# A change to a kernel

A Trainium2 kernel in raw Bass. Each change is traced through the code before it is run; then its result is given, and at the end why.

## The inputs

The reference program's inputs, by name, type and shape:

~~~text
L0_attn_a_x: float32 [8, 512, 1024]
L0_attn_a_wq_w: float32 [1024, 1024]
L0_attn_a_wq_b: float32 [1024]
L0_attn_a_wk_w: float32 [32, 1024]
L0_attn_a_wk_b: float32 [32]
L0_attn_a_wv_w: float32 [32, 1024]
L0_attn_a_wv_b: float32 [32]
L0_attn_a_wo_w: float32 [1024, 1024]
L0_attn_a_wo_b: float32 [1024]
L0_attn_b_w_down: float32 [128, 1024]
L0_attn_b_b_down: float32 [128]
L0_attn_b_w_up: float32 [1024, 128]
L0_attn_b_b_up: float32 [1024]
L0_attn_b_gate1: float32 []
L0_attn_b_hy_in_w: float32 [552, 128]
L0_attn_b_hy_conv_w: float32 [288, 1, 7]
L0_attn_b_hy_conv_b: float32 [288]
L0_attn_b_hy_dt_bias: float32 [4]
L0_attn_b_hy_A_log: float32 [4]
L0_attn_b_hy_D: float32 [4]
L0_attn_b_hy_fcD_w: float32 [4, 256]
L0_attn_b_hy_norm_w: float32 [256]
L0_attn_b_hy_out_w: float32 [128, 256]
L0_ffn_W_base: float32 [1024, 1024]
L0_ffn_b_base: float32 [1024]
L0_ffn_enc0: float32 [32, 1024]
L0_ffn_enc1: float32 [8, 1024]
L0_ffn_coefs0: float32 [3, 1024, 32]
L0_ffn_coefs1: float32 [3, 1024, 8]
L0_ffn_mask0: bool [3, 1024, 32]
L0_ffn_mask1: bool [3, 1024, 8]
~~~

## The kernel

This version passes the check below. Parts that the changes do not touch are left out, as marked.

~~~python
from contextlib import ExitStack
import concourse.bass as bass
from concourse import mybir
P = 128
EPS = 1e-5
ALU = mybir.AluOpType
ACT = mybir.ActivationFunctionType
AX = mybir.AxisListType
F32 = mybir.dt.float32
F32R = mybir.dt.float32r
BF16 = mybir.dt.bfloat16
U8 = mybir.dt.uint8
def attention_program(nc, x, wq_t, wkv_t, wo_t, bq, bkv, kv_scale, bo, ident, ident_b, causal_b, wq_split, x1):
    BATCH, T, D = x.shape
    HEAD = wkv_t.shape[1] // 4
    TILES, CH = T // P, D // P
    GROUPS, GH = D // P, P // HEAD
    HALF = 512
    KROWS = 3 * HEAD
    FIT = [min(GH, TILES // (i + 1)) for i in range(TILES)]
    IN_GROUP = [(i, range(j, j + FIT[i])) for i in range(TILES) for j in range(0, GH, FIT[i])]
    PER_GROUP = len(IN_GROUP)
    UNITS = GROUPS * PER_GROUP
    S_RING, P_RING, T_RING, STAT = 3, 3, 2, 8
    T_LAG, AV_LAG = 2, 3
    KV, PROJ, XT0 = 2, 3, 4
    Q_UNITS = 4
    INV_AT, SPREAD_AT, COPY_AT, SCALE_AT, HIGH_AT, LOW_AT = 2, 8, 9, 9, 10, 10
    def unit(u):
        i, heads = IN_GROUP[u % PER_GROUP]
        return u // PER_GROUP, i, heads, (i + 1) * P
    def finishing(s, at):
        return s // PER_GROUP - 1 if s >= PER_GROUP and s % PER_GROUP == at else None
    with ExitStack() as ctx:
        def sb(name, shape, dt=F32):
            return ctx.enter_context(nc.sbuf_tensor(name, shape, dt))
        def sem(name):
            return ctx.enter_context(nc.semaphore(name))
        wo_hi, wo_lo = sb("wo_hi", [P, CH, D], F32R), sb("wo_lo", [P, CH, D], F32R)
        wkv_hi, wkv_lo = sb("wkv_hi", [P, CH, P], F32R), sb("wkv_lo", [P, CH, P], F32R)
        wq_hi, wq_lo = sb("wq_hi", [P, CH, P], F32R), sb("wq_lo", [P, CH, P], F32R)
        x_ring = sb("x_ring", [P, 2, D])
        r_ring = sb("r_ring", [P, 2, D])
        xn_hi, xn_lo = sb("xn_hi", [P, CH, T], F32R), sb("xn_lo", [P, CH, T], F32R)
        at_hi, at_lo = sb("at_hi", [P, CH, T], F32R), sb("at_lo", [P, CH, T], F32R)
        q_stack = sb("q_stack", [KROWS, 2, GH, T], F32R)
        k_stack = sb("k_stack", [KROWS, T], F32R)
        v_pad = sb("v_pad", [P, TILES, 7 * HEAD])
        probs = sb("probs", [P, P_RING, T])
        probs_t = sb("probs_t", [P, T_RING, T])
        neg_max = sb("neg_max", [P, STAT, GH])
        den, inv_den = sb("den", [P, 2, TILES, GH]), sb("inv_den", [P, 2, TILES, GH])
        inv_rows, att = sb("inv_rows", [P, T]), sb("att", [P, T])
        stats, mean_var = sb("stats", [P, 2, 2, 6]), sb("mean_var", [P, 2, 2])
        var_eps, inv_std, neg_half = sb("var_eps", [P, 2]), sb("inv_std", [P, 2]), sb("neg_half", [P, 1])
        bo_rows = sb("bo_rows", [P, D])
        bq_sb, bkv_sb, kvs_sb, bkv_scaled = sb("bq_sb", [P, CH]), sb("bkv_sb", [P, 1]), sb("kvs_sb", [P, 1]), sb("bkv_scaled", [P, 1])
        ident_sb, identb_sb, causal_sb = sb("ident_sb", [P, P]), sb("identb_sb", [P, P], BF16), sb("causal_sb", [P, P], BF16)
        ps = ctx.enter_context(nc.psum_tensor("ps_attn", [P, 8, HALF], F32))
        params_in, stage_in, stage_used, staged_hi, staged_lo = (sem("params_in"), [sem("stage_in_0"), sem("stage_in_1")], sem("stage_used"),
                                                                 sem("staged_hi"), sem("staged_lo"))
        wq_out, setup_done, bkv_ready = sem("wq_out"), sem("setup_done"), sem("bkv_ready")
        DMA = 16
        staged = [(wkv_t.rearrange("(c p) m -> p c m", p=P), wkv_hi[:, :, :], wkv_lo[:, :, :])]
        for w in (wq_t, wo_t):
            staged += [(w[c * P:(c + 1) * P, :], wo_hi[:, c, :], wo_lo[:, c, :]) for c in range(CH)]
        WQ_STAGED = 1 + CH
        def stage(n):
            s = r_ring[:, n % 2, :]
            return s.rearrange("p (c m) -> p c m", c=CH) if n == 0 else s
        with nc.Block() as block:
            @block.sync
            def _(sp):
                params = [(ident_sb[:, :], ident), (identb_sb[:, :], ident_b), (causal_sb[:, :], causal_b),
                          (bo_rows[:, :], bo), (bq_sb[:, :], bq), (bkv_sb[:, :], bkv), (kvs_sb[:, :], kv_scale)]
                for dst, src in params:
                    sp.dma_start(dst, src).then_inc(params_in, DMA)
                for n, (src, _, _) in enumerate(staged):
                    if n >= 2:
                        sp.wait_ge(staged_lo, n - 1)
                    sp.dma_start(stage(n), src).then_inc(stage_in[n % 2], DMA)
                    if n == WQ_STAGED - 1:
                        sp.wait_ge(staged_lo, WQ_STAGED)
                        for c in range(CH):
                            for part, w in ((0, wo_hi), (1, wo_lo)):
                                sp.dma_start(wq_split[part, :, :, c, :].rearrange("g p m -> p g m"),
                                             w[:, c, :].bitcast(F32).rearrange("p (g m) -> p g m", g=GROUPS)).then_inc(wq_out, DMA)
                        sp.wait_ge(wq_out, 2 * CH * DMA)
            @block.gpsimd
            def _(pool):
                nc.gpsimd.memset(neg_half[:, :], -0.5).then_inc(setup_done, 1)
                nc.gpsimd.memset(v_pad[:, :, :], 0.0).then_inc(setup_done, 1)
                pool.wait_ge(params_in, 7 * DMA)
                nc.gpsimd.tensor_tensor(bkv_scaled[:, :], bkv_sb[:, :], kvs_sb[:, :], ALU.mult).then_inc(bkv_ready, 1)
                pool.wait_ge(setup_done, 2)
            @block.scalar
            def _(act):
                for n, (_, hi, _) in enumerate(staged):
                    act.wait_ge(stage_in[n % 2], DMA * (n // 2 + 1))
                    if n == WQ_STAGED:
                        act.wait_ge(wq_out, 2 * CH * DMA)
                    nc.scalar.copy(hi, stage(n)).then_inc(staged_hi, 1)
                act.wait_ge(bkv_ready, 1)
                act.wait_ge(params_in, 7 * DMA)
            @block.vector
            def _(dve):
                for n, (_, hi, lo) in enumerate(staged):
                    dve.wait_ge(staged_hi, n + 1)
                    nc.vector.tensor_tensor(lo, stage(n), hi.bitcast(F32), ALU.subtract).then_inc(staged_lo, 1)
                dve.wait_ge(setup_done, 2)
                dve.wait_ge(params_in, 7 * DMA)
            @block.tensor
            def _(pe):
                pe.wait_ge(params_in, 7 * DMA)
                pe.wait_ge(staged_lo, len(staged))
        row_sems = []
        def row_sem(name):
            row_sems.append(sem(name))
            return row_sems[-1]
        x_in, stats_done, mv_done, eps_done, std_done, xn_done = ([row_sem("x_in_0"), row_sem("x_in_1")], row_sem("stats_done"), row_sem("mv_done"),
                                                                  row_sem("eps_done"), row_sem("std_done"), row_sem("xn_done"))
        xt_ready, xhi_done, xlo_done = row_sem("xt_ready"), row_sem("xhi_done"), row_sem("xlo_done")
        kv_ready, kv_done, khi_done, k_done, vt_ready, v_done = (row_sem("kv_ready"), row_sem("kv_done"), row_sem("khi_done"),
                                                                 row_sem("k_done"), row_sem("vt_ready"), row_sem("v_done"))
        wq_in, q_ready, qhi_done, qlo_done, qre_in = (row_sem("wq_in"), row_sem("q_ready"), row_sem("qhi_done"), row_sem("qlo_done"),
                                                        row_sem("qre_in"))
        s_ready, max_done, exp_done, inv_done, wide_done, spread_ready, spread_done, att_done = (
            row_sem("s_ready"), row_sem("max_done"), row_sem("exp_done"), row_sem("inv_done"), row_sem("wide_done"), row_sem("spread_ready"),
            row_sem("spread_done"), row_sem("att_done"))
        pt_ready, pt_done, av_done, ohi_done, olo_done = (row_sem("pt_ready"), row_sem("pt_done"), row_sem("av_done"),
                                                          row_sem("ohi_done"), row_sem("olo_done"))
        r_in, r_bias, y_ready, y_used, x1_done, x1_out = ([row_sem("r_in_0"), row_sem("r_in_1")], row_sem("r_bias"), row_sem("y_ready"), row_sem("y_used"),
                                                          row_sem("x1_done"), [row_sem("x1_out_0"), row_sem("x1_out_1")])
        def row(b, nxt):
            def q_count(g):
                return g if b is not None else g - GROUPS + 1
            def wq_count(g):
                return g - 1 if b is not None else g - GROUPS + 1
            with nc.Block(no_gpsimd_drain=True) as block:
                @block.sync
                def _(sp):
                    def load_x(t):
                        if t >= 2:
                            sp.wait_ge(xt_ready, 2 * (t - 1))
                        sp.dma_start(x_ring[:, t % 2, :], x[nxt, t * P:(t + 1) * P, :]).then_inc(x_in[t % 2], DMA)
                    def load_wq(g):
                        if b is not None or g > GROUPS:
                            sp.wait_ge(q_ready, q_count(g - 1))
                        for part, w in ((0, wq_hi), (1, wq_lo)):
                            sp.dma_start(w[:, :, :].bitcast(F32), wq_split[part, g % GROUPS]).then_inc(wq_in, DMA)
                    def q_repeat(g):
                        sp.wait_ge(qhi_done, q_count(g) * GH)
                        if 2 <= g < GROUPS:
                            sp.wait_ge(s_ready, (g - 1) * PER_GROUP)
                        sp.dma_start(q_stack[2 * HEAD:3 * HEAD, g % 2, :, :].bitcast(F32),
                                     q_stack[0:HEAD, g % 2, :, :].bitcast(F32)).then_inc(qre_in, DMA)
                    def load_r(t):
                        if t >= 2:
                            sp.wait_ge(x1_out[t % 2], (t // 2) * DMA)
                        sp.dma_start(r_ring[:, t % 2, :], x[b, t * P:(t + 1) * P, :]).then_inc(r_in[t % 2], DMA)
                    def store(t):
                        sp.wait_ge(x1_done, t + 1)
                        sp.dma_start(x1[b, t * P:(t + 1) * P, :], r_ring[:, t % 2, :]).then_inc(x1_out[t % 2], DMA)
                    if nxt is not None:
                        load_x(0)
                        load_x(1)
                    if b is not None:
# ... lines 168 to 195 left out
                def _(pool):
                    def inv_sqrt(t):
                        pool.wait_ge(mv_done, t + 1)
                        nc.gpsimd.tensor_scalar(var_eps[:, t % 2:t % 2 + 1], mean_var[:, t % 2, 1:2], EPS, None,
                                                ALU.add).then_inc(eps_done, 1)
                        pool.wait_ge(eps_done, t + 1)
                        nc.gpsimd.tensor_tensor(inv_std[:, t % 2:t % 2 + 1], var_eps[:, t % 2:t % 2 + 1], neg_half[:, :],
                                                ALU.pow).then_inc(std_done, 1)
                    def widen(g):
                        pool.wait_ge(inv_done, g + 1)
                        if g:
                            pool.wait_ge(olo_done, g)
                        nc.gpsimd.tensor_copy(att[:, :].rearrange("p (i j d) -> p i j d", i=TILES, j=GH),
                                              inv_den[:, g % 2, :, :, None].to_broadcast([P, TILES, GH, HEAD])).then_inc(wide_done, 1)
                    def add_bias(t):
                        pool.wait_ge(r_in[t % 2], (t // 2 + 1) * DMA)
                        nc.gpsimd.tensor_tensor(r_ring[:, t % 2, :], r_ring[:, t % 2, :], bo_rows[:, :],
                                                ALU.add).then_inc(r_bias, 1)
                    if b is not None:
                        add_bias(0)
                        add_bias(1)
                        for g in range(GROUPS - 1):
                            widen(g)
                    if nxt is not None:
                        inv_sqrt(0)
                        inv_sqrt(1)
                    if b is not None:
                        widen(GROUPS - 1)
                    if nxt is not None:
                        inv_sqrt(2)
                        inv_sqrt(3)
                    if b is not None:
                        add_bias(2)
                        add_bias(3)
                @block.scalar
                def _(act):
                    def q_high(g, j):
                        if j == 0:
                            act.wait_ge(q_ready, q_count(g))
                            if 2 <= g < GROUPS:
                                act.wait_ge(s_ready, (g - 1) * PER_GROUP)
                        rows = slice(j * HEAD, (j + 1) * HEAD)
                        nc.scalar.activation(q_stack[0:HEAD, g % 2, j, :], ps[rows, PROJ, :], ACT.Identity,
                                             bias=bq_sb[rows, g % GROUPS:g % GROUPS + 1]).then_inc(qhi_done, 1)
                    def finish_copy(g):
                        act.wait_ge(spread_ready, g + 1)
                        if g:
                            act.wait_ge(att_done, g)
                        nc.scalar.copy(inv_rows[:, :], ps[:, PROJ, :]).then_inc(spread_done, 1)
                    def finish_high(g):
                        act.wait_ge(att_done, g + 1)
                        nc.scalar.copy(at_hi[:, g, :], att[:, :]).then_inc(ohi_done, 1)
                    def x_high(t):
                        for h in range(2):
                            act.wait_ge(xt_ready, 2 * t + h + 1)
                            nc.scalar.copy(xn_hi[:, 4 * h:4 * h + 4, t * P:(t + 1) * P],
                                           ps[:, XT0 + h, :].rearrange("p (c t) -> p c t", t=P)).then_inc(xhi_done, 1)
                    if b is not None:
                        for s in range(UNITS):
                            g, i, heads, n = unit(s)
                            if s % PER_GROUP == 0 and g >= 2:
                                act.wait_ge(inv_done, g - 1)
                            act.wait_ge(max_done, s + 1)
                            if s >= P_RING:
                                act.wait_ge(pt_ready, s - P_RING + 1)
                            for m, j in enumerate(heads):
                                exp = nc.scalar.activation(probs[:, s % P_RING, m * n:(m + 1) * n],
                                                           ps[:, s % S_RING, m * n:(m + 1) * n], ACT.Exp,
                                                           bias=neg_max[:, s % STAT, m:m + 1], accum_out=den[:, g % 2, i, j:j + 1])
                            exp.then_inc(exp_done, 1)
                            if g + 1 < GROUPS and 0 <= s % PER_GROUP - Q_UNITS < GH:
                                q_high(g + 1, s % PER_GROUP - Q_UNITS)
                            if (done := finishing(s, COPY_AT)) is not None:
                                finish_copy(done)
                            if (done := finishing(s, HIGH_AT)) is not None:
                                finish_high(done)
                    if nxt is not None:
                        x_high(0)
                    if b is not None:
                        finish_copy(GROUPS - 1)
                    if nxt is not None:
                        x_high(1)
                    if b is not None:
                        finish_high(GROUPS - 1)
                    if nxt is not None:
                        x_high(2)
                        x_high(3)
                        act.wait_ge(kv_ready, 1)
                        if b is not None:
                            act.wait_ge(olo_done, GROUPS)
                        nc.scalar.activation(att[:, :], ps[:, KV, :], ACT.Identity, bias=bkv_scaled[:, :],
                                             scale=kvs_sb[:, :]).then_inc(kv_done, 1)
                        for j in range(GH):
                            q_high(GROUPS, j)
                @block.vector
                def _(dve):
                    def q_low(g, j):
                        dve.wait_ge(qhi_done, (q_count(g) - 1) * GH + j + 1)
                        rows = slice(j * HEAD, (j + 1) * HEAD)
                        nc.vector.scalar_tensor_tensor(q_stack[HEAD:2 * HEAD, g % 2, j, :], ps[rows, PROJ, :],
                                                       bq_sb[rows, g % GROUPS:g % GROUPS + 1],
                                                       q_stack[0:HEAD, g % 2, j, :].bitcast(F32), ALU.add, ALU.subtract
                                                       ).then_inc(qlo_done, 1)
                    def finish_inverse(g):
                        dve.wait_ge(exp_done, (g + 1) * PER_GROUP)
                        if g >= 2:
                            dve.wait_ge(wide_done, g - 1)
                        nc.vector.reciprocal(inv_den[:, g % 2, :, :], den[:, g % 2, :, :]).then_inc(inv_done, 1)
                    def finish_scale(g):
                        dve.wait_ge(av_done, (g + 1) * PER_GROUP)
                        dve.wait_ge(spread_done, g + 1)
                        if g:
                            dve.wait_ge(olo_done, g)
                        nc.vector.tensor_tensor(att[:, :], ps[:, 6 + g % 2, :], inv_rows[:, :], ALU.mult).then_inc(att_done, 1)
                    def finish_low(g):
                        dve.wait_ge(ohi_done, g + 1)
                        nc.vector.tensor_tensor(at_lo[:, g, :], att[:, :], at_hi[:, g, :].bitcast(F32),
                                                ALU.subtract).then_inc(olo_done, 1)
                    def moments(t):
                        dve.wait_ge(x_in[t % 2], (t // 2 + 1) * DMA)
                        for h in range(2):
                            nc.vector.bn_stats(stats[:, t % 2, h, :], x_ring[:, t % 2, h * HALF:(h + 1) * HALF]).then_inc(stats_done, 1)
                        dve.wait_ge(stats_done, (t + 1) * 2)
                        nc.vector.bn_aggr(mean_var[:, t % 2, :], stats[:, t % 2, :, :]).then_inc(mv_done, 1)
                    def normalise(t):
                        dve.wait_ge(mv_done, t + 1)
                        dve.wait_ge(std_done, t + 1)
                        nc.vector.tensor_scalar(x_ring[:, t % 2, :], x_ring[:, t % 2, :], mean_var[:, t % 2, 0:1],
                                                inv_std[:, t % 2:t % 2 + 1], ALU.subtract, ALU.mult).then_inc(xn_done, 1)
                    def x_low(t):
                        for h in range(2):
                            dve.wait_ge(xhi_done, 2 * t + h + 1)
                            cols = (slice(None), slice(4 * h, 4 * h + 4), slice(t * P, (t + 1) * P))
                            nc.vector.tensor_tensor(xn_lo[cols], ps[:, XT0 + h, :].rearrange("p (c t) -> p c t", t=P),
                                                    xn_hi[cols].bitcast(F32), ALU.subtract).then_inc(xlo_done, 1)
                    def add_residual(t):
                        dve.wait_ge(r_bias, t + 1)
                        for h in range(2):
                            dve.wait_ge(y_ready, 2 * t + h + 1)
                            half = r_ring[:, t % 2, h * HALF:(h + 1) * HALF]
                            add = nc.vector.tensor_tensor(half, ps[:, h, :], half, ALU.add)
                            if h == 0:
                                add.then_inc(y_used, 1)
                            else:
                                add.then_inc(x1_done, 1)
                    if b is not None:
                        for s in range(UNITS + AV_LAG):
                            if s >= AV_LAG:
                                u = s - AV_LAG
                                _, _, heads, n = unit(u)
                                dve.wait_ge(pt_ready, u + 1)
                                if u >= T_RING:
                                    dve.wait_ge(av_done, u - T_RING + 1)
                                cols = slice(0, n * len(heads))
                                nc.vector.tensor_copy(probs_t[:, u % T_RING, cols], ps[:, 4 + u % T_RING, cols]).then_inc(pt_done, 1)
                            if s < UNITS:
                                g, i, heads, n = unit(s)
                                dve.wait_ge(s_ready, s + 1)
                                nc.vector.tensor_reduce(neg_max[:, s % STAT, 0:len(heads)],
                                                        ps[:, s % S_RING, 0:n * len(heads)].rearrange("p (j k) -> p j k", k=n),
                                                        AX.X, ALU.max, negate=True).then_inc(max_done, 1)
                                if g + 1 < GROUPS and 0 <= s % PER_GROUP - Q_UNITS < GH:
                                    q_low(g + 1, s % PER_GROUP - Q_UNITS)
                                if (done := finishing(s, INV_AT)) is not None:
                                    finish_inverse(done)
                                if (done := finishing(s, SCALE_AT)) is not None:
                                    finish_scale(done)
                                if (done := finishing(s, LOW_AT)) is not None:
                                    finish_low(done)
                                if nxt is not None and s // PER_GROUP == GROUPS - 1 and s % PER_GROUP in (3, 4, 5, 6):
                                    tile, part = divmod(s % PER_GROUP - 3, 2)
                                    (normalise if part else moments)(tile)
                        finish_inverse(GROUPS - 1)
                    elif nxt is not None:
                        for t in range(2):
                            moments(t)
                            normalise(t)
                    if nxt is not None:
                        x_low(0)
                        x_low(1)
                    if b is not None:
                        finish_scale(GROUPS - 1)
                        finish_low(GROUPS - 1)
                    if nxt is not None:
                        for t in (2, 3):
                            moments(t)
                            normalise(t)
                    if b is not None:
                        add_residual(0)
                    if nxt is not None:
                        x_low(2)
                    if b is not None:
                        add_residual(1)
                    if nxt is not None:
                        x_low(3)
                        dve.wait_ge(kv_done, 1)
                        nc.vector.tensor_copy(k_stack[:, :], att[0:KROWS, :]).then_inc(khi_done, 1)
                        dve.wait_ge(khi_done, 1)
                        low = slice(2 * HEAD, 3 * HEAD)
                        nc.vector.tensor_tensor(k_stack[low, :], att[low, :], k_stack[low, :].bitcast(F32),
                                                ALU.subtract).then_inc(k_done, 1)
                        dve.wait_ge(vt_ready, 1)
                        nc.vector.tensor_copy(v_pad[:, :, (GH - 1) * HEAD:GH * HEAD],
                                              ps[:, KV, 0:TILES * HEAD].rearrange("p (k d) -> p k d", d=HEAD)).then_inc(v_done, 1)
                        for j in range(GH):
                            q_low(GROUPS, j)
                        dve.wait_ge(k_done, 1)
                        dve.wait_ge(v_done, 1)
                    if b is not None:
                        add_residual(2)
                        add_residual(3)
                @block.tensor
                def _(pe):
                    def split_product(out, a_hi, a_lo, b_hi, b_lo, first, last):
                        nc.tensor.matmul(out, a_hi, b_hi, start=first, stop=False)
                        nc.tensor.matmul(out, a_lo, b_hi, start=False, stop=False)
                        return nc.tensor.matmul(out, a_hi, b_lo, start=False, stop=last)
                    def q_part(g, chunks):
                        for c in chunks:
                            if c == 0:
                                if wq_count(g):
                                    pe.wait_ge(wq_in, wq_count(g) * 2 * DMA)
                            mm = split_product(ps[:, PROJ, :], wq_hi[:, c, :], wq_lo[:, c, :], xn_hi[:, c, :], xn_lo[:, c, :],
                                               c == 0, c == CH - 1)
                            if c == CH - 1:
                                mm.then_inc(q_ready, 1)
                    def finish_spread(g):
                        pe.wait_ge(wide_done, g + 1)
                        pe.wait_ge(qlo_done, min(g + 2, GROUPS - 1) * GH)
                        if g:
                            pe.wait_ge(spread_done, g)
                        for i in range(TILES):
                            mm = nc.tensor.matmul(ps[:, PROJ, i * P:(i + 1) * P], att[:, i * P:(i + 1) * P], ident_sb[:, :],
                                                  start=True, stop=True)
                        mm.then_inc(spread_ready, 1)
                    def transposes(t):
                        pe.wait_ge(xn_done, t + 1)
                        for h in range(2):
                            if t:
                                pe.wait_ge(xlo_done, 2 * (t - 1) + h + 1)
                            for c in range(4):
                                mm = nc.tensor.transpose(ps[:, XT0 + h, c * P:(c + 1) * P],
                                                         x_ring[:, t % 2, (4 * h + c) * P:(4 * h + c + 1) * P], ident_sb[:, :])
                            mm.then_inc(xt_ready, 1)
                    def output(t):
                        for h in range(2):
                            if t:
                                if h:
                                    pe.wait_ge(x1_done, t)
                                else:
                                    pe.wait_ge(y_used, t)
                            for c in range(CH):
                                if t == 0 and h == 0 and c >= CH - 2:
                                    pe.wait_ge(olo_done, c + 1)
                                tok = slice(t * P, (t + 1) * P)
                                out = slice(h * HALF, (h + 1) * HALF)
                                mm = split_product(ps[:, h, :], at_hi[:, c, tok], at_lo[:, c, tok], wo_hi[:, c, out],
                                                   wo_lo[:, c, out], c == 0, c == CH - 1)
                            mm.then_inc(y_ready, 1)
                    if b is not None:
                        for s in range(UNITS + AV_LAG):
                            if s < UNITS:
                                g, i, heads, n = unit(s)
                                if s % PER_GROUP == 0 and g:
                                    pe.wait_ge(qlo_done, g * GH)
                                    pe.wait_ge(qre_in, g * DMA)
                                if s >= S_RING:
                                    pe.wait_ge(exp_done, s - S_RING + 1)
                                for m, j in enumerate(heads):
                                    cols = ps[:, s % S_RING, m * n:(m + 1) * n]
                                    nc.tensor.matmul(cols, q_stack[:, g % 2, j, i * P:(i + 1) * P], k_stack[:, 0:n],
                                                     start=True, stop=False)
                                    mm = nc.tensor.matmul(cols[:, n - P:n], identb_sb[:, :], causal_sb[:, :], start=False, stop=True)
                                mm.then_inc(s_ready, 1)
                                q_unit = s % PER_GROUP
                                if q_unit < Q_UNITS and g + 1 < GROUPS:
                                    if q_unit == 0 and g:
                                        pe.wait_ge(qlo_done, g * GH)
                                        if g >= 2:
                                            pe.wait_ge(spread_done, g - 1)
                                    q_part(g + 1, range(q_unit * CH // Q_UNITS, (q_unit + 1) * CH // Q_UNITS))
                                if (done := finishing(s, SPREAD_AT)) is not None:
                                    finish_spread(done)
                            if T_LAG <= s < UNITS + T_LAG:
                                u = s - T_LAG
                                g, i, heads, n = unit(u)
                                pe.wait_ge(exp_done, u + 1)
                                if u >= T_RING:
                                    pe.wait_ge(pt_done, u - T_RING + 1)
                                for k in range(n * len(heads) // P):
                                    mm = nc.tensor.transpose(ps[:, 4 + u % T_RING, k * P:(k + 1) * P],
                                                             probs[:, u % P_RING, k * P:(k + 1) * P], ident_sb[:, :])
                                mm.then_inc(pt_ready, 1)
                            if s >= AV_LAG:
                                u = s - AV_LAG
                                g, i, heads, n = unit(u)
                                pe.wait_ge(pt_done, u + 1)
                                if u % PER_GROUP == 0 and g >= 2:
                                    pe.wait_ge(att_done, g - 1)
                                for m, j in enumerate(heads):
                                    for k in range(i + 1):
                                        lead = (GH - 1 - j) * HEAD
                                        cols = slice(m * n + k * P, m * n + (k + 1) * P)
                                        mm = nc.tensor.matmul(ps[:, 6 + g % 2, i * P:(i + 1) * P], v_pad[:, k, lead:lead + P],
                                                              probs_t[:, u % T_RING, cols],
                                                              start=(j == 0 and k == 0), stop=(j == GH - 1 and k == i))
                                mm.then_inc(av_done, 1)
                    if nxt is not None:
# ... lines 504 to 537 left out
def mixer_program(nc, x1, w, c, out):
    L, T, D = x1.shape
    PB = P // L
    TILES = 4
    STEPS = T // (PB * TILES)
    CH = D // P
    HALF = 512
    COLS = TILES * P
    DM = 128
    DIN, NH, DST, TAPS = 2 * DM, 4, 16, 7
    HD = DIN // NH
    C_ROW = 32
    RANK = w["enc"].shape[0]
    EXPERTS = w["coefs"].shape[2]
    SCALING = 0.5
    SP_STEPS = 13
    DMA = 16
    NORMS = [(1, 0), (1, 1), (2, 0), (1, 2), (2, 1), (1, 3), (2, 2), (2, 3), (3, 0), (3, 1), (3, 2), (3, 3)]
    KIND2 = [e for e, (k, _) in enumerate(NORMS) if k == 2]
    GEMMS = [e for e, (k, _) in enumerate(NORMS) if k != 2]
    Y0, XT0, DOWN, UP0 = 0, 2, 4, 5
    with ExitStack() as ctx:
        def sb(name, shape, dt=F32):
            return ctx.enter_context(nc.sbuf_tensor("m_" + name, shape, dt))
        def sem(name):
            return ctx.enter_context(nc.semaphore("m_" + name))
# ... lines 564 to 597 left out
        ps = ctx.enter_context(nc.psum_tensor("ps_mixer", [P, 8, HALF], F32))
        PARAMS = (len(names) + len(con) + 3) * DMA
# ... lines 600 to 604 left out
        def stage(n):
            return xs[:, n % 2, :]
        with nc.Block() as block:
# ... lines 608 to 627 left out
            def _(pool):
                nc.gpsimd.memset(neg_half[:, :], -0.5).then_inc(setup, 1)
                nc.gpsimd.memset(cb_fw[:, :, :], 0.0).then_inc(setup, 1)
                nc.gpsimd.memset(cb_bw[:, :, :], 0.0).then_inc(setup, 1)
                pool.wait_ge(setup, 3)
            @block.scalar
            def _(act):
                act.wait_ge(params_in, PARAMS)
                nc.scalar.activation(alpha[:, :], par["gate"][:, :], ACT.Exp, scale=-1.0).then_inc(gate_exp, 1)
                nc.scalar.activation(a_row[:, :], par["a_log"][:, :], ACT.Exp).then_inc(a_exp, 1)
                for n in range(CH + 1):
                    act.wait_ge(sum_done, n + 1)
                    if n < CH:
                        nc.scalar.copy(w_hi[:, n, :], xn[:, n % 2, :]).then_inc(whi_done, 1)
                    else:
                        nc.scalar.copy(wd_hi[:, :, :], xn[:, n % 2, :].rearrange("p (c m) -> p c m", c=CH)).then_inc(whi_done, 1)
# ... lines 644 to 687 left out
            def _(pe):
# ... lines 689 to 699 left out
                for n in range(CH):
                    if n >= 2:
                        pe.wait_ge(sum_done, n - 1)
                    for h in range(2):
                        nc.tensor.matmul(ps[:, 2 + 2 * (n % 2) + h, :], enc[:, n * P:(n + 1) * P],
                                         basis[:, h * HALF:(h + 1) * HALF], start=True, stop=True).then_inc(delta_ready, 1)
        step_sems = []
        def step_sem(name):
            step_sems.append(sem(name))
            return step_sems[-1]
# ... lines 710 to 733 left out
        with nc.Fori(0, STEPS) as i:
            with nc.Block(no_gpsimd_drain=True) as block:
                @block.sync
                def _(sp):
                    for t in range(TILES):
                        sp.dma_start(xs[:, t, :], x1_v[i, t]).then_inc(x_in[t], DMA)
                    for t in range(TILES):
                        sp.wait_ge(y_added, 2 * (TILES + t + 1))
                        sp.dma_start(out_v[i, t], xs[:, t, :]).then_inc(out_sent, DMA)
                    sp.wait_ge(out_sent, TILES * DMA)
                @block.gpsimd
                def _(pool):
                    def inv_sqrt(e):
                        pool.wait_ge(mv_done, e + 1)
                        s = slice(e % 2, e % 2 + 1)
                        nc.gpsimd.tensor_scalar(var_eps[:, s], mean_var[:, e % 2, 1:2], EPS, None, ALU.add).then_inc(eps_done, 1)
                        pool.wait_ge(eps_done, e + 1)
                        nc.gpsimd.tensor_tensor(inv_std[:, s], var_eps[:, s], neg_half[:, 0:1], ALU.pow).then_inc(std_done, 1)
                    def post(e):
                        kind, t = NORMS[e]
                        pool.wait_ge(xn_done, e + 1)
                        if kind == 2:
                            nc.gpsimd.tensor_tensor(xs[:, t, :], xs[:, t, :], xn[:, e % 2, :], ALU.add).then_inc(up_bias, 1)
                            pool.wait_ge(up_bias, KIND2.index(e) + 1)
                        b = par["up_b"] if kind == 2 else par["base_b"]
                        nc.gpsimd.tensor_tensor(xs[:, t, :], xs[:, t, :], b[:, :], ALU.add).then_inc(post_done, 1)
                    def softplus(q):
                        step = [SP_STEPS * q]
                        def then(op):
                            op.then_inc(sp_step, 1)
                            step[0] += 1
                            pool.wait_ge(sp_step, step[0])
# ... lines 766 to 774 left out
                    def hydra_inv_std(q):
                        pool.wait_ge(sq_done, TILES * (q + 1))
                        nc.gpsimd.tensor_scalar(y_std[:, :], sum_sq[:, :], 1.0 / DIN, EPS, ALU.mult, ALU.add).then_inc(ystd_done, 1)
                        pool.wait_ge(ystd_done, q + 1)
                        nc.gpsimd.tensor_tensor(y_inv[:, :], y_std[:, :], neg_half[:, :], ALU.pow).then_inc(yinv_done, 1)
                    first = [e for e in range(len(NORMS)) if NORMS[e][0] != 3]
                    for e in first:
                        inv_sqrt(e)
# ... lines 783 to 787 left out
                    for q in range(2):
                        softplus(q)
                        hydra_inv_std(q)
                    for e in range(len(first), len(NORMS)):
                        inv_sqrt(e)
                        if e > len(first):
                            post(e - 1)
                    post(len(NORMS) - 1)
                @block.scalar
                def _(act):
                    def x_high(e):
                        for h in range(2):
                            act.wait_ge(xt_ready, 2 * e + h + 1)
                            nc.scalar.copy(xt_hi[:, e % 2, 4 * h:4 * h + 4, :],
                                           ps[:, XT0 + h, :].rearrange("p (c t) -> p c t", t=P)).then_inc(xhi_done, 1)
                    def gelu(e):
                        t = NORMS[e][1]
                        act.wait_ge(down_ready, KIND2.index(e) + 1)
                        nc.scalar.activation(h_mid[:, t * P:(t + 1) * P], ps[:, DOWN, 0:P], ACT.Gelu,
                                             bias=par["down_b"][:, :]).then_inc(h_done, 1)
                    def hydra(q):
# ... lines 809 to 837 left out
                        if q == 0:
                            act.wait_ge(o_ready, 1)
                            nc.scalar.copy(h_next[:, :], ps[:, 6, :]).then_inc(h_new, 1)
                    first = [e for e in range(len(NORMS)) if NORMS[e][0] != 3]
                    for e in range(0, len(first), 2):
                        x_high(e)
                        x_high(e + 1)
# ... lines 845 to 848 left out
                    hydra(1)
                    for e in range(len(first), len(NORMS)):
                        x_high(e)
                @block.vector
                def _(dve):
# ... lines 854 to 872 left out
                    def x_low(e):
                        for h in range(2):
                            dve.wait_ge(xhi_done, 2 * e + h + 1)
                            part = (slice(None), e % 2, slice(4 * h, 4 * h + 4), slice(None))
                            nc.vector.tensor_tensor(xt_lo[part], ps[:, XT0 + h, :].rearrange("p (c t) -> p c t", t=P),
                                                    xt_hi[part].bitcast(F32), ALU.subtract).then_inc(xlo_done, 1)
                    def add(e):
                        t, g = NORMS[e][1], GEMMS.index(e)
                        dve.wait_ge(post_done, e + 1)
                        for h in range(2):
                            dve.wait_ge(y_ready, 2 * g + h + 1)
                            half = xs[:, t, h * HALF:(h + 1) * HALF]
                            nc.vector.tensor_tensor(half, ps[:, Y0 + h, :], half, ALU.add).then_inc(y_added, 1)
                    def add_up(t):
                        dve.wait_ge(post_done, KIND2[t] + 1)
                        for h in range(2):
                            dve.wait_ge(up_ready, 2 * t + h + 1)
                            half = xs[:, t, h * HALF:(h + 1) * HALF]
                            nc.vector.tensor_tensor(half, ps[:, UP0 + h, :], half, ALU.add).then_inc(up_added, 1)
                    def hydra(q):
# ... lines 893 to 916 left out
                        dve.wait_ge(sp_done, q + 1)
                        nc.vector.tensor_scalar(dt_raw[:, :, :], dt_raw[:, :, :], 0.0, None, ALU.max).then_inc(dt_step, 1)
                        dve.wait_ge(dt_step, 4 * q + 2)
                        nc.vector.scalar_tensor_tensor(dt[:, :, :], sp_log[:, :, :], 2.0, dt_raw[:, :, :], ALU.mult,
# ... lines 921 to 964 left out
                        def mix(t):
                            if t >= 2:
                                dve.wait_ge(ym_ready, TILES * q + t - 1)
                            nc.vector.tensor_tensor(
                                mixer[:, t % 2, :, :].rearrange("p h (l b) -> p h l b", b=PB),
                                cb[:, t, :].rearrange("p (l b) -> p l b", b=PB)[:, None, :, :].to_broadcast([P, NH, L, PB]),
                                weight[:, t, :, :, None].to_broadcast([P, NH, L, PB]), ALU.mult).then_inc(mixer_done, 1)
                        def gate(t):
                            dve.wait_ge(ym_ready, TILES * q + t + 1)
                            if t == 0:
                                dve.wait_ge(z_done, 2 * (q + 1))
                            nc.vector.tensor_tensor(yz[:, t, :], ps[:, 6 + t % 2, 0:DIN], z_gate[:, t, :], ALU.mult).then_inc(yz_done, 1)
# ... lines 977 to 1018 left out
                def _(pe):
                    def transposes(e):
                        pe.wait_ge(xn_done, e + 1)
                        for h in range(2):
                            if e:
                                pe.wait_ge(xlo_done, 2 * (e - 1) + h + 1)
                            for k in range(4):
                                mm = nc.tensor.transpose(ps[:, XT0 + h, k * P:(k + 1) * P],
                                                         xn[:, e % 2, (4 * h + k) * P:(4 * h + k + 1) * P], con["ident"][:, :])
                            mm.then_inc(xt_ready, 1)
                    def split_product(out, a_hi, a_lo, b_hi, b_lo, first, last):
                        nc.tensor.matmul(out, a_hi, b_hi, start=first, stop=False)
                        nc.tensor.matmul(out, a_lo, b_hi, start=False, stop=False)
                        return nc.tensor.matmul(out, a_hi, b_lo, start=False, stop=last)
                    def gemm(e):
                        g, s = GEMMS.index(e), e % 2
                        pe.wait_ge(xlo_done, 2 * (e + 1))
                        for h in range(2):
                            if g:
                                pe.wait_ge(y_added, 2 * (g - 1) + h + 1)
                            cols = slice(h * HALF, (h + 1) * HALF)
                            for k in range(CH):
                                mm = split_product(ps[:, Y0 + h, :], xt_hi[:, s, k, :], xt_lo[:, s, k, :], w_hi[:, k, cols],
                                                   w_lo[:, k, cols], k == 0, k == CH - 1)
                            mm.then_inc(y_ready, 1)
                    def down(e):
                        s, n = e % 2, KIND2.index(e)
                        pe.wait_ge(xlo_done, 2 * (e + 1))
                        if n:
                            pe.wait_ge(h_done, n)
                        for k in range(CH):
                            mm = split_product(ps[:, DOWN, 0:P], wd_hi[:, k, :], wd_lo[:, k, :], xt_hi[:, s, k, :],
                                               xt_lo[:, s, k, :], k == 0, k == CH - 1)
                        mm.then_inc(down_ready, 1)
                    def up(t):
                        for h in range(2):
                            if t:
                                pe.wait_ge(up_added, 2 * (t - 1) + h + 1)
                            nc.tensor.matmul(ps[:, UP0 + h, :], h_out[:, t * P:(t + 1) * P], par["up_t"][:, h * HALF:(h + 1) * HALF],
                                             start=True, stop=True).then_inc(up_ready, 1)
                    def hydra(q):
                        h = h_mid if q == 0 else h_next
                        if q == 0:
                            pe.wait_ge(h_done, TILES)
                        else:
                            pe.wait_ge(h_new, 1)
                        nc.tensor.matmul(ps[:, 4, :], par["wx_t"][:, 0:P], h[:, :], start=True, stop=True).then_inc(xbc_ready, 1)
                        nc.tensor.matmul(ps[:, 5, :], par["wx_t"][:, P:2 * P], h[:, :], start=True, stop=True).then_inc(xbc_ready, 1)
                        nc.tensor.matmul(ps[0:C_ROW + DST, 6, :], par["wbc_t"][:, :], h[:, :], start=True, stop=True).then_inc(xbc_ready, 1)
                        for t in range(TILES):
                            nc.tensor.matmul(ps[:, 7, t * 2 * NH:(t + 1) * 2 * NH], h[:, t * P:(t + 1) * P], par["wdt_t"][:, :],
                                             start=True, stop=True).then_inc(dt_ready, 1)
                        taps = 3 * (TAPS - 1) * q + 3 * (TAPS - 2)
                        for k in range(2):
                            pe.wait_ge(taps_done, taps + k + 1)
                            for t in range(2 * k, 2 * k + 2):
                                mm = nc.tensor.matmul(ps[:, 4 + k, (t % 2) * DIN:(t % 2 + 1) * DIN], h[:, t * P:(t + 1) * P],
                                                      par["wz_t"][:, :], start=True, stop=True)
                            mm.then_inc(z_ready, 1)
                        pe.wait_ge(xf_done, 2 * (q + 1))
# ... lines 1079 to 1090 left out
                        for t in range(TILES):
                            cols = slice(t * P, (t + 1) * P)
                            mm = nc.tensor.matmul(ps[:, 4, cols], b_feat[:, cols], c_feat[:, cols], start=True, stop=True)
                        mm.then_inc(cb_ready, 1)
                        pe.wait_ge(z_done, 2 * q + 2)
# ... lines 1096 to 1100 left out
                        for d, between in ((0, "later"), (1, "earlier")):
                            n = TILES * NH * L
                            mm = nc.tensor.matmul(ps[:, 5, d * n:(d + 1) * n], con[between][:, :],
                                                  dt_reach[:, :, d * NH:(d + 1) * NH, :].rearrange("p t h l -> p t (h l)"),
                                                  start=True, stop=True)
                        mm.then_inc(decay_ready, 1)
                        pe.wait_ge(xtok_done, 2 * (q + 1))
                        for t in range(TILES):
# ... lines 1109 to 1111 left out
                            for n in range(NH):
                                cols = slice(n * HD, (n + 1) * HD)
                                mm = nc.tensor.matmul(ps[:, 6 + t % 2, cols], mixer[:, t % 2, n, :], x_tok[:, t, cols],
                                                      start=True, stop=True)
                            mm.then_inc(ym_ready, 1)
                        pe.wait_ge(w_done, q + 1)
# ... lines 1118 to 1151 left out
def inverse_transform(n):
    import numpy as np
    k = np.arange(n)
    out = np.empty((n, n))
    out[0] = 1.0 / np.sqrt(n)
    for f in range(1, (n - 1) // 2 + 1):
        angle = 2.0 * np.pi * ((f * k) % n) / n
        out[2 * f - 1] = np.sqrt(2.0 / n) * np.cos(angle)
        out[2 * f] = np.sqrt(2.0 / n) * np.sin(angle)
    if n % 2 == 0:
        out[n - 1] = np.where(k % 2 == 0, 1.0, -1.0) / np.sqrt(n)
    return out.astype(np.float32)
def kernel(**inputs):
# ... lines 1165 to 1170 left out
    a = {n: np.asarray(v) for n, v in inputs.items()}
    att = {n[len("L0_attn_a_"):]: v for n, v in a.items() if n.startswith("L0_attn_a_")}
    hyd = {n[len("L0_attn_b_"):]: v for n, v in a.items() if n.startswith("L0_attn_b_")}
    ffn = {n[len("L0_ffn_"):]: v for n, v in a.items() if n.startswith("L0_ffn_")}
    x = att["x"]
    L, T, D = x.shape
    head = att["wk_w"].shape[0]
    PB = P // L
    NH, DIN = hyd["hy_fcD_w"].shape
    DM = hyd["w_down"].shape[0]
    DST = (hyd["hy_in_w"].shape[0] - 2 * DIN - 2 * NH) // 2
    TAPS = hyd["hy_conv_w"].shape[2]
    C_ROW = 32
    def rows(v, n=P):
        return np.broadcast_to(v.reshape(1, -1), (n, v.size))
    def chunks(m):
        return m.reshape(-1, P, m.shape[1]).transpose(1, 0, 2)
    def bc_rows(m):
        out = np.zeros((C_ROW + DST,) + m.shape[1:], m.dtype)
        out[:DST], out[C_ROW:] = m[:DST], m[DST:]
        return out
    def conv_rows(m):
        out = np.zeros((P, 3, m.shape[1]), m.dtype)
        out[:, 0], out[:, 1], out[:C_ROW + DST, 2] = m[:P], m[P:2 * P], bc_rows(m[DIN:])
        return out
# ... lines 1196 to 1231 left out
    def declare(group, prefix):
        aps = {}
        for n, v in group.items():
            v = arrays[prefix + n] = np.ascontiguousarray(v)
            aps[n] = nc.dram_tensor(prefix + n, v.shape, mb.dt.from_np(v.dtype), kind="ExternalInput").ap()
        return aps
    at, mx, cn = declare(attn, "in_a_"), declare(mix, "in_m_"), declare(consts, "in_c_")
    out = nc.dram_tensor("out_0", x.shape, F32, kind="ExternalOutput").ap()
    wq_split = nc.dram_tensor("wq_split", (2, D // P, P, D // P, P), F32).ap()
    x1 = nc.dram_tensor("x1", x.shape, F32).ap()
# ... lines 1242 to 1247 left out
~~~

## The check

Each version is built for the chip and then run in the instruction-level simulator with its race detector on. The run must end, and the outputs must be finite and agree with the reference within bounds. A version can fail by a data race, a semaphore race, a deadlock, NaN or inf, wrong values, a read of memory that it has not written, or a refusal by the build. The simulator fills memory that was never written with NaN and refuses most reads of bytes that still belong to an earlier tile.

## Change 1, to the kernel above

~~~diff
--- before.py
+++ after.py
@@ -339,9 +339,15 @@
                             else:
                                 add.then_inc(x1_done, 1)
                     if b is not None:
-                        for s in range(UNITS + AV_LAG):
-                            if s >= AV_LAG:
-                                u = s - AV_LAG
+                        for s in range(UNITS + T_LAG):
+                            if s < UNITS:
+                                g, i, heads, n = unit(s)
+                                dve.wait_ge(s_ready, s + 1)
+                                nc.vector.tensor_reduce(neg_max[:, s % STAT, 0:len(heads)],
+                                                        ps[:, s % S_RING, 0:n * len(heads)].rearrange("p (j k) -> p j k", k=n),
+                                                        AX.X, ALU.max, negate=True).then_inc(max_done, 1)
+                            if s >= T_LAG:
+                                u = s - T_LAG
                                 _, _, heads, n = unit(u)
                                 dve.wait_ge(pt_ready, u + 1)
                                 if u >= T_RING:
@@ -349,13 +355,8 @@
                                 cols = slice(0, n * len(heads))
                                 nc.vector.tensor_copy(probs_t[:, u % T_RING, cols], ps[:, 4 + u % T_RING, cols]).then_inc(pt_done, 1)
                             if s < UNITS:
-                                g, i, heads, n = unit(s)
-                                dve.wait_ge(s_ready, s + 1)
-                                nc.vector.tensor_reduce(neg_max[:, s % STAT, 0:len(heads)],
-                                                        ps[:, s % S_RING, 0:n * len(heads)].rearrange("p (j k) -> p j k", k=n),
-                                                        AX.X, ALU.max, negate=True).then_inc(max_done, 1)
-                                if g + 1 < GROUPS and 0 <= s % PER_GROUP - Q_UNITS < GH:
-                                    q_low(g + 1, s % PER_GROUP - Q_UNITS)
+                                if g + 1 < GROUPS and 0 <= s % PER_GROUP - Q_UNITS - 1 < GH:
+                                    q_low(g + 1, s % PER_GROUP - Q_UNITS - 1)
                                 if (done := finishing(s, INV_AT)) is not None:
                                     finish_inverse(done)
                                 if (done := finishing(s, SCALE_AT)) is not None:
~~~

### Trace

1. Hunks in order.
 - The DVE loop runs `range(UNITS + T_LAG)` instead of `UNITS + AV_LAG`.
 - The `tensor_reduce` into `neg_max` (reads `ps` banks 0-2, waits `s_ready`, increments `max_done`) moves to the top of the trip.
 - The copy of PSUM banks 4-5 into `probs_t` (waits `pt_ready` and `av_done`, increments `pt_done`) now takes `u = s - T_LAG` and follows the reduce.
 - `q_low` (reads bank 3, writes `q_stack`, increments `qlo_done`) moves from `s % PER_GROUP` = Q_UNITS + j to Q_UNITS + 1 + j.

2. Sizes. `v_pad` is 7*HEAD wide and is sliced `lead:lead + P` with lead up to (GH-1)*HEAD, so GH = 4 and HEAD = 32. Four tiles give TILES = 4. FIT = 4, 2, 1, 1, so a group has 1 + 2 + 4 + 4 = 11 units. Two 512-wide halves give D = 1024, so CH = GROUPS = 8 and UNITS = 88.

3. Does the shorter loop drop a copy? The last trip is s = 89, u = 87 = UNITS - 1. The first is s = 2, u = 0. All 88 copies remain, so `pt_done` still reaches 88.

4. Names: the copy branch rebinds `heads` and `n` but not `g`. The later `q_low(g + 1, ...)` still uses the `g` from `unit(s)`, and the reduce has already consumed its own `heads` and `n`. No wrong index arises.

5. Is the copy ordered with PE on ordinary trips? On trip 5, DVE copies u = 3. It waits for `pt_ready` >= 4, given by PE's transposes of unit 3 on PE trip 5, and `av_done` >= 2, given by PE trip 4. PE trip 5 puts `s_ready` = 6 before the transposes, so DVE's reduce can run first. The transposes need `exp_done` >= 4 and `pt_done` >= 2, both from earlier trips. The AV matmul needs `pt_done` >= 3, from DVE trip 4. This progresses, but DVE trip s now depends on a PE instruction late in PE trip s.

6. Can anything that PE awaits before those transposes come from later in the same DVE trip? The candidates are PE's waits inside `if s < UNITS`. At s = 11, `qlo_done` >= 4 is needed; `q_low(1, 3)` runs on DVE trip 8, so this one is satisfied. The wait `exp_done` >= s - 2 concerns unit s - 3, whose maximum came earlier. The remaining candidate is `finish_spread` at SPREAD_AT = 8.

7. First meeting: s = 19, since 19 // 11 = 1, 19 % 11 = 8 and `finishing` returns 0. PE issues scores 19 (`s_ready` = 20), then in `finish_spread(0)` executes `pe.wait_ge(qlo_done, min(g + 2, GROUPS - 1) * GH)`, which is 8. Only afterwards does it reach `u = s - T_LAG` = 17, whose transposes raise `pt_ready` to 18.

8. Which trip supplies the eighth `qlo_done`? `q_low(1, 0..3)` ran on DVE trips 5-8, giving 4. `q_low(2, j)` runs at 19 % 11 - 5 = 3 for j = 3, so j = 0, 1, 2 ran on trips 16, 17, 18, giving 7. The eighth is on DVE trip 19, after the copy. That copy has u = 17 and executes `dve.wait_ge(pt_ready, u + 1)`, 18. PE has transposed units 0 to 16, so `pt_ready` is 17.

9. Can another increment break the circle? `qlo_done` is raised only in `q_low`. In a row with b set, `q_count(1)` is 1 and `q_low` waits on `(q_count(g) - 1) * GH + j + 1`, so row counts start at zero; the reset itself lies in omitted lines. `pt_ready` is raised only by PE's transposes. Each queue meets its waits in program order, so PE cannot jump to the transposes and DVE cannot jump to `q_low`. ACT adds nothing: `exp` 19 can run, then trip 20 waits for `max_done` >= 21.

10. In the former order, `q_low(2, 3)` fell on DVE trip 18, whose copy was u = 15, transposed on PE trip 17. The eighth increment therefore arrived without PE trip 19. Both the later `q_low` position and the earlier copy are needed for the cycle.

11. Other places: `finish_inverse(0)` on trip 13 waits `exp_done` >= 11, and units 0-10 are past by then. ACT's `q_high(2, 3)` on trip 18 precedes `q_low(2, 3)`. Bank 3 stays guarded by the same `qlo_done` waits. No race was found in the moved copy, since it keeps both its waits.

12. Forecast: PE holds at `qlo_done` >= 8 with 7 present, and DVE holds at `pt_ready` >= 18 with 17 present, on every schedule, in the first row with b set. Nothing earlier fails. A deadlock is expected.

Verdict before the run: it deadlocks (chance of passing: 3 in 100).

### Result

The version deadlocked.

~~~text
DeadlockException: Deadlock detected!
simulate(): machine quiescent with 21 timeline(s) still parked — deadlock:
  Core 0: DVE waits for PE, PE waits for DVE.
  The program has branches, so an instruction said to be still to come may never run.
  Core 0: DVE is stuck at I-1164 (EventSemaphore, just before kernel.py:356): pt_ready (Sem138) is 17 and must be >= 18. PE I-1745 (Matmult, kernel.py:487) adds 1 on each pass of its loop, and PE is stuck in that loop at I-2005; 175 more instructions would add to it.
  Core 0: PE is stuck at I-2005 (Matmult, kernel.py:429): qlo_done (Sem128) is 7 and must be >= 8. DVE I-1081 (TensorScalarPtr, kernel.py:295) adds 1 on each pass of its loop, and DVE is stuck in that loop at I-1164; 59 more instructions would add to it.
  Core 0: PL is stuck at I-603 (EventSemaphore, just before kernel.py:208): inv_done (Sem133) is 1 and must be >= 2. DVE I-1129 (Reciprocal, kernel.py:303) adds 1 on each pass of its loop, and DVE is stuck in that loop at I-1164; 15 more instructions would add to it.
  Core 0: ACT is stuck at I-724 (EventSemaphore, just before kernel.py:262): max_done (Sem131) is 20 and must be >= 21. DVE I-1059 (TensorReduce, kernel.py:346) adds 1 on each pass of 
~~~

## Trying a fix

Steps 7 and 8 already found this fault: PE holds in finish_spread(0) at qlo_done 7 of 8, DVE at pt_ready 17 of 18 before q_low(2, 3). PL and ACT follow; ACT's message line is cut. The repair must put q_low ahead of the copy, keeping its later trip and T_LAG.

~~~diff
--- before.py
+++ after.py
@@ -347,4 +347,6 @@
                                                         ps[:, s % S_RING, 0:n * len(heads)].rearrange("p (j k) -> p j k", k=n),
                                                         AX.X, ALU.max, negate=True).then_inc(max_done, 1)
+                                if g + 1 < GROUPS and 0 <= s % PER_GROUP - Q_UNITS - 1 < GH:
+                                    q_low(g + 1, s % PER_GROUP - Q_UNITS - 1)
                             if s >= T_LAG:
                                 u = s - T_LAG
@@ -356,6 +358,4 @@
                                 nc.vector.tensor_copy(probs_t[:, u % T_RING, cols], ps[:, 4 + u % T_RING, cols]).then_inc(pt_done, 1)
                             if s < UNITS:
-                                if g + 1 < GROUPS and 0 <= s % PER_GROUP - Q_UNITS - 1 < GH:
-                                    q_low(g + 1, s % PER_GROUP - Q_UNITS - 1)
                                 if (done := finishing(s, INV_AT)) is not None:
                                     finish_inverse(done)
~~~

On DVE trip 19, q_low(2, 3) now runs before the copy of unit 17. It needs only qhi_done 8, which ACT gives on trip 18 without PE trip 19, so PE leaves finish_spread and transposes unit 17. Later groups repeat this pattern. Counts, buffers and waits are unchanged. The remaining risk is a second circle through the finish calls or left-out lines; the printed finish waits are all met by earlier or matching trips. Chance of passing: 93 in 100.

The patched version passed the check.

The run confirms that with `q_low` ahead of the copy the kernel ends with accepted values; the patched version was not run on a chip. The patch cures the fault and keeps the lag and the later trip, but each copy on a `q_low` trip now follows its `qhi_done` wait. "The repair must put q_low ahead of the copy" is too strong: on PE, `finish_spread` could instead follow the transposes.

## Why change 1 failed

The deciding rule comes from the code: each stream meets its waits in program order. An increment placed behind a wait cannot supply the engine that has yet to satisfy that wait.

Before the change, the last `q_low` of a group ran a trip before `finish_spread`, and the copy lagged by `AV_LAG`, so its unit had been transposed on an earlier PE trip.

A chip would hang too by the same waits (not run); the Trainium skill's page "Debugging Trainium Hangs" lists unsatisfiable semaphore waits as a cause.

The trace in hindsight. The cause was reached correctly, and steps 7 and 8 decided it.

Step 10 recounts too: moving only the copy would leave `q_low(2, 3)` on trip 18, and moving only `q_low` would leave trip 19 copying unit 16, so either alone avoids this cycle. Step 9 left the semaphore reset between rows to omitted lines; the result supports its counts, since the printed `qlo_done` of 7 fits trip 19 with row counts starting at zero. Step 11's claim of no race in the moved copy is tested by the deadlocked run only as far as that run got. The patched version passed with the copy and the reduce where the change put them, but with `q_low` ahead of the copy.

To carry over. When a change shortens the lag between two engines or delays an increment, run the first trip of each kind that has an extra wait, here the one with `finish_spread`. Check that no increment it needs now stands behind a wait on work that the waiting engine issues later.
